# A change to a kernel

A Trainium2 kernel in Tile. Each change is traced through the code before it is run; then its result is given, and at the end why.

## The kernel

This version passes the check below.

~~~python
from contextlib import ExitStack
import concourse.bass as bass
import concourse.tile as tile
from concourse import mybir
from concourse.masks import make_identity
from concourse._compat import with_exitstack
F32 = mybir.dt.float32
BF16 = mybir.dt.bfloat16
I32 = mybir.dt.int32
U8 = mybir.dt.uint8
AF = mybir.ActivationFunctionType
ALU = mybir.AluOpType
AX = mybir.AxisListType
BIG = 2.0 ** 100
LN_EPS = 1e-5
COS_EPS = 1e-8
THRESHOLD = 0.1
SUM_MAX = 2.0 ** 60
class Weights:
    def __init__(self, nc, const, a):
        P, D, DH = 128, a["x"].shape[2], 64
        self.nc, self.const, self.a = nc, const, a
        self.ident = const.tile([P, P], F32, name="ident")
        make_identity(nc, self.ident)
        self.wm, self.bm = self.load_w("map_wT", "wm"), self.load_b("map_b", "bm")
        self.gt = const.tile([P, P], F32, name="gt")
        nc.vector.memset(self.gt, 0.0)
        for j in range(2):
            nc.scalar.dma_start(out=self.gt[j * DH:(j + 1) * DH, j * DH:(j + 1) * DH], in_=a["gcn_WT"])
        self.gb = const.tile([P, D // P], F32, name="gb")
        nc.scalar.dma_start(out=self.gb, in_=a["gcn_map_b"].rearrange("(c p) -> p c", p=P))
        self.ident_b = const.tile([P, P], BF16, name="ident_b")
        nc.vector.tensor_copy(self.ident_b, self.ident)
        self.ones = const.tile([P, DH], F32, name="ones")
        nc.vector.memset(self.ones, 1.0)
        self.blk32 = const.tile([P, 32], F32, name="blk32")
        nc.vector.memset(self.blk32, 0.0)
        self.sel = const.tile([P, 2, P], F32, name="sel")
        for j in range(2):
            nc.vector.memset(self.blk32[j * DH:(j + 1) * DH, j * 16:(j + 1) * 16], 1.0)
            for k in range(2):
                r = 32 * k + 16 * j
                nc.vector.tensor_add(self.sel[:, k, j * DH:(j + 1) * DH], self.ident[:, r:r + 1].to_broadcast([P, DH]),
                                     self.ident[:, r + DH:r + DH + 1].to_broadcast([P, DH]))
        self.wc = const.tile([P, D // P, D], F32, name="wc")
        self.bc = const.tile([P, D], F32, name="bc")
    def load_w(self, key, name):
        ap = self.a[key]
        t = self.const.tile([128, ap.shape[0] // 128, ap.shape[1]], F32, name=name)
        self.nc.gpsimd.dma_start(out=t, in_=ap.rearrange("(c p) f -> p c f", p=128))
        return t
    def load_seven(self, key, name):
        ap = self.a[key]
        half = ap.shape[0] // 2
        t = self.const.tile([128, 7, half // 128, half], F32, name=name)
        for n, (i, j) in enumerate(((0, 0), (1, 0), (1, 1), (0, 1))):
            block = ap[i * half:(i + 1) * half, j * half:(j + 1) * half]
            self.nc.gpsimd.dma_start(out=t[:, n], in_=block.rearrange("(c p) f -> p c f", p=128))
        return t
    def finish_seven(self, t):
        sub = self.nc.vector.tensor_sub
        sub(t[:, 5], t[:, 2], t[:, 3])
        sub(t[:, 3], t[:, 3], t[:, 0])
        sub(t[:, 4], t[:, 2], t[:, 3])
        sub(t[:, 6], t[:, 1], t[:, 4])
    def load_b(self, key, name):
        ap = self.a[key]
        t = self.const.tile([128, ap.shape[0] // 128], F32, name=name)
        self.nc.scalar.dma_start(out=t, in_=ap.rearrange("(c p) -> p c", p=128))
        return t
    def load_rest(self):
        self.wq, self.bq = self.load_seven("q_wT", "wq"), self.load_b("q_b", "bq")
        self.wk, self.bk = self.load_seven("k_wT", "wk"), self.load_b("k_b", "bk")
        self.wv1 = self.load_w("Wv", "wv1")
        self.wq1, self.wk1 = self.load_w("Wq", "wq1"), self.load_w("Wk", "wk1")
        self.wo1 = self.load_w("Wo", "wo1")
        bo = self.a["bo"]
        self.bo_b = self.const.tile([128, bo.shape[0]], F32, name="bo_b")
        self.nc.gpsimd.dma_start(out=self.bo_b, in_=bass.AP(tensor=bo.tensor, offset=bo.offset,
                                                            ap=[[0, 128], [1, bo.shape[0]]]))
    def load_folded(self, gws):
        gw = self.a["gcn_map_w"].rearrange("(c p) f -> p c f", p=128)
        for k, t in enumerate(gws):
            self.nc.gpsimd.dma_start(out=t, in_=gw[:, 2 * k:2 * k + 2, :])
    def fold(self, gws, gbb, bank):
        nc, P = self.nc, 128
        NKC = self.wc.shape[1]
        nc.vector.tensor_copy(gbb, self.gb[:, :, None].to_broadcast([P, NKC, P]))
        p = bank("p_bc", [P, NKC * P])
        for k in range(NKC):
            nc.tensor.matmul(p[:, k * P:(k + 1) * P], gbb[:, k, :], self.gt, start=True, stop=True)
        nc.vector.tensor_copy(self.bc, p)
        for c in range(NKC):
            p = bank(f"p_wc{c}", [P, NKC * P])
            for k in range(NKC):
                nc.tensor.matmul(p[:, k * P:(k + 1) * P], gws[k // 2][:, k % 2, c * P:(c + 1) * P], self.gt,
                                 start=True, stop=True)
            nc.vector.tensor_copy(self.wc[:, c, :], p)
@with_exitstack
def fast_path(ctx, tc, a, w, chk, out):
    nc = tc.nc
    x, adj = a["x"], a["adj"]
    B, S, D = x.shape
    P, DH = 128, 64
    H0, NKC = D // DH, D // P
    INNER = a["Wq"].shape[1]
    NIC = INNER // P
    NT = S // P
    SCALE = DH ** -0.5
    io = ctx.enter_context(tc.tile_pool(name="io", bufs=4))
    sb2 = ctx.enter_context(tc.tile_pool(name="sb2", bufs=2))
    sb1 = ctx.enter_context(tc.tile_pool(name="sb1", bufs=1))
    small = ctx.enter_context(tc.tile_pool(name="small", bufs=4))
    ring = ctx.enter_context(tc.tile_pool(name="ring", bufs=8, space=bass.MemoryType.PSUM))
    x_t = x.rearrange("b (t p) d -> b p t d", p=P)
    adj_t = adj.rearrange("b (t p) c -> b p t c", p=P)
    out_t = out.rearrange("b (t p) d -> b p t d", p=P)
    def bank(name, shape=(P, 2, S), dtype=F32):
        return ring.tile(list(shape), dtype, tag="bank", name=name)
    class Graph:
        pass
    def load(i):
        g = Graph()
        g.i, g.last, g.q, g.d = i, i == B - 1, {}, {}
        g.xs = io.tile([P, NT, D], F32, tag="xs", name=f"xs{i}")
        nc.sync.dma_start(out=g.xs, in_=x_t[i])
        g.ad = io.tile([P, NT, S], U8, tag="ad", name=f"ad{i}", bufs=3)
        nc.sync.dma_start(out=g.ad, in_=adj_t[i])
        return g
    def moments(g, tag):
        st = small.tile([P, NT, 6], F32, tag="st", name=f"st{tag}")
        g.mv = small.tile([P, NT, 2], F32, tag="mv", name=f"mv{tag}")
        for t in range(NT):
            nc.vector.bn_stats(st[:, t, :], g.xs[:, t, :])
            nc.vector.bn_aggr(g.mv[:, t, :], st[:, t, :])
        g.rs = small.tile([P, NT], F32, tag="rs", name=f"rs{tag}")
        nc.vector.tensor_scalar_add(g.rs, g.mv[:, :, 1], LN_EPS)
    def deviations(g):
        nc.scalar.activation(g.rs, g.rs, AF.Sqrt)
        nc.vector.reciprocal(g.rs, g.rs)
    def normalized(g, tag):
        g.xn = []
        for t in range(NT):
            xn = sb2.tile([P, D], F32, tag="xn", name=f"xn{tag}_{t}")
            nc.vector.tensor_scalar(xn, g.xs[:, t, :], g.mv[:, t, 0:1], g.rs[:, t:t + 1],
                                    op0=ALU.subtract, op1=ALU.mult)
            g.xn.append(xn)
    def turned(g, tag):
        hT = sb1.tile([P, NKC, S], F32, tag="hT", name=f"hT{tag}")
        for t, xn in enumerate(g.xn):
            p = bank(f"p_t{tag}_{t}", [P, NKC, P])
            for c in range(NKC):
                nc.tensor.transpose(p[:, c, :], xn[:, c * P:(c + 1) * P], w.ident)
            nc.scalar.activation(hT[:, :, t * P:(t + 1) * P], p, AF.Relu)
        return hT
    def features_first(wt, src, ms, name):
        p = bank(name)
        nk = wt.shape[1]
        for n, m in enumerate(ms):
            for c in range(nk):
                nc.tensor.matmul(p[:, n, :], wt[:, c, m * P:(m + 1) * P], src[:, c, :],
                                 start=(c == 0), stop=(c == nk - 1))
        return p
    HC = NKC // 2
    def left_factors(src, name):
        a = [src[:, HC * k:HC * (k + 1), t * P:(t + 1) * P] for t in range(2) for k in range(2)]
        ss = sb1.tile([P, 4, HC, P], F32, tag="wide", name=f"ss{name}")
        nc.gpsimd.tensor_add(ss[:, 0], a[2], a[3])
        nc.gpsimd.tensor_sub(ss[:, 1], ss[:, 0], a[0])
        nc.gpsimd.tensor_sub(ss[:, 2], a[0], a[2])
        nc.gpsimd.tensor_sub(ss[:, 3], a[1], ss[:, 1])
        return a + [ss[:, k] for k in range(4)]
    def seven_products(left, wt, bias, dst, name):
        a11, a12, a21, a22, s1, s2, s3, s4 = left
        pa = bank(f"{name}_a", [P, 2, HC, P])
        pb = bank(f"{name}_b", [P, 2, HC, P])
        pc = bank(f"{name}_c", [P, HC, P])
        opened = set()
        def product(p, region, block, src):
            for f in range(HC):
                for c in range(HC):
                    nc.tensor.matmul(region[:, f, :], wt[:, block, c, f * P:(f + 1) * P], src[:, c, :],
                                     start=p not in opened, stop=True, skip_group_check=True)
                    opened.add(p)
        def biased(region, features, what, bufs=2):
            t = sb1.tile([P, HC, P], F32, tag=f"u{what}", name=f"u{what}{name}", bufs=bufs)
            for f in range(HC):
                m = HC * features + f
                nc.scalar.activation(t[:, f, :], region[:, f, :], AF.Identity, bias=bias[:, m:m + 1])
            return t
        def out(tokens, features, x, y):
            nc.vector.tensor_add(dst[:, HC * features:HC * (features + 1), tokens * P:(tokens + 1) * P], x, y)
        product("a", pa[:, 0], 1, a12)
        p2 = biased(pa[:, 0], 0, 2, bufs=1)
        product("a", pa[:, 1], 0, a11)
        out(0, 0, pa[:, 1], p2)
        yield
        product("c", pc, 6, a22)
        p4 = biased(pc, 0, 4)
        yield
        product("b", pb[:, 0], 3, s1)
        p5 = biased(pb[:, 0], 1, 5)
        product("b", pb[:, 1], 2, s4)
        yield
        product("a", pa[:, 1], 4, s2)
        u4 = sb1.tile([P, HC, P], F32, tag="uu", name=f"uu{name}")
        nc.vector.tensor_add(u4, pa[:, 1], p5)
        out(0, 1, pb[:, 1], u4)
        yield
        product("a", pa[:, 1], 5, s3)
        out(1, 1, pa[:, 1], p5)
        out(1, 0, pa[:, 1], p4)
    def edges(g):
        g.adb = sb1.tile([P, NT, S], BF16, tag="adb", name=f"adb{g.i}")
        nc.gpsimd.tensor_copy(g.adb, g.ad)
        g.keep = small.tile([P, NT], F32, tag="keep", name=f"keep{g.i}")
        nc.gpsimd.tensor_scalar(g.keep, g.ad[:, :, 0], -1.0, 1.0, op0=ALU.mult, op1=ALU.add)
    def masks(g):
        pa = bank(f"p_a{g.i}", [P, NT, S], BF16)
        for j in range(NT):
            for t in range(NT):
                nc.tensor.transpose(pa[:, j, t * P:(t + 1) * P], g.adb[:, t, j * P:(j + 1) * P], w.ident_b)
        g.mask0 = sb2.tile([P, NT * S], BF16, tag="mask0", name=f"mask0_{g.i}")
        g.mask1 = sb2.tile([P, NT * S], BF16, tag="mask1", name=f"mask1_{g.i}", bufs=3)
        paf = pa.rearrange("p j q -> p (j q)")
        nc.scalar.copy(g.mask1, paf)
        nc.scalar.activation(g.mask0, paf, AF.Copy, scale=-1.0, bias=1.0)
    def mapped(g):
        g.mT = sb1.tile([P, NKC, S], F32, tag="mT", name=f"mT{g.i}")
        g.sq = []
        for n in range(NKC // 2):
            p = features_first(w.wm, g.hT, (2 * n, 2 * n + 1), f"p_m{g.i}_{n}")
            for m in (2 * n, 2 * n + 1):
                nc.vector.tensor_scalar_add(g.mT[:, m, :], p[:, m - 2 * n, :], w.bm[:, m:m + 1])
            sq = sb2.tile([P, 2, S], F32, tag="sq", name=f"sq{g.i}_{n}")
            nc.scalar.activation(sq, g.mT[:, 2 * n:2 * n + 2, :], AF.Square)
            g.sq.append(sq)
        g.left = left_factors(g.mT, f"q{g.i}")
    def messages(g, t):
        if t == 0:
            g.sem = sb1.tile([P, NT, D], F32, tag="sem", name=f"sem{g.i}")
        p = bank(f"p_s{g.i}_{t}", [P, D])
        for c in range(NKC):
            nc.tensor.matmul(p, g.hT[:, c, t * P:(t + 1) * P], w.wc[:, c, :], start=(c == 0), stop=(c == NKC - 1))
        nc.vector.tensor_add(g.sem[:, t, :], p, w.bc)
    def norms(g):
        p = bank(f"p_n{g.i}", [P, S])
        for c in range(NKC):
            nc.tensor.matmul(p[32 * c:32 * (c + 1), :], w.blk32, g.sq[c // 2][:, c % 2, :], start=True, stop=True)
        return p
    def lengths(g, p):
        g.rn = sb1.tile([P, S], F32, tag="rn", name=f"rn{g.i}")
        nc.vector.tensor_scalar_max(g.rn, p, COS_EPS * COS_EPS)
    def spread(g):
        ps = [bank(f"p_b{g.i}_{h}") for h in range(2)]
        for k in range(2):
            for h in range(2):
                r = slice(h * DH, (h + 1) * DH)
                nc.tensor.matmul(ps[h][:, k, :], w.sel[r, k, :], g.rn[r, :], start=True, stop=True)
        g.nT = sb1.tile([P, NKC, S], F32, tag="nT", name=f"nT{g.i}")
        for h in range(2):
            c = slice(2 * h, 2 * h + 2)
            nc.vector.tensor_mul(g.nT[:, c, :], g.mT[:, c, :], ps[h])
    def queries_and_keys(g):
        g.qT = sb1.tile([P, NKC, S], F32, tag="qT", name=f"qT{g.i}")
        g.kT = sb1.tile([P, NKC, S], F32, tag="kT", name=f"kT{g.i}")
        q = seven_products(g.left, w.wq, w.bq, g.qT, f"p_q{g.i}")
        k = seven_products(g.left, w.wk, w.bk, g.kT, f"p_k{g.i}")
        for step in (q, k, q, q, k, q, k, k, q, k):
            next(step, None)
    def products(rows, cols, c, name):
        ps = [bank(f"{name}_{s}", [P, NT, S]) for s in range(2)]
        for j in range(NT):
            for s in range(2):
                h = slice(s * DH, (s + 1) * DH)
                nc.tensor.matmul(ps[s][:, j, :], rows[h, c, j * P:(j + 1) * P], cols[h, c, :], start=True, stop=True)
        return ps
    def exps(ps, mask, name):
        e = sb2.tile([P, 2, NT * S], F32, tag="e", name=f"e{name}", bufs=6)
        for s, p in enumerate(ps):
            nc.scalar.activation(e[:, s, :], p.rearrange("p j q -> p (j q)"), AF.Exp, scale=SCALE)
        nc.vector.tensor_mul(e, e, mask[:, None, :].to_broadcast([P, 2, NT * S]))
        return e
    def far(ps, e, name):
        q = sb2.tile([P, 2, NT * S], F32, tag="a", name=f"a{name}", bufs=4)
        for s, p in enumerate(ps):
            nc.vector.scalar_tensor_tensor(q[:, s, :], p.rearrange("p j q -> p (j q)"), THRESHOLD, e[:, s, :],
                                           op0=ALU.is_gt, op1=ALU.mult)
        return q
    def halves(e, name):
        d = sb2.tile([P, 2, S], F32, tag="d", name=f"d{name}", bufs=6)
        nc.gpsimd.tensor_add(d, e[:, :, :S], e[:, :, S:])
        return d
    def weighed(av, n, vs, q, h0):
        for j in range(NT):
            for s in range(2):
                nc.tensor.matmul(av[s * DH:(s + 1) * DH, n, :], vs[:, j, (h0 + s) * DH:(h0 + s + 1) * DH],
                                 q[:, s, j * S:(j + 1) * S], start=(j == 0), stop=(j == NT - 1))
    def far_off(g, c, co):
        g.q[c] = far(co, g.e[c], f"{g.i}_{c}")
        if not g.last:
            nc.gpsimd.tensor_add(g.e[c], g.e[c], g.q[c])
            g.d[c] = halves(g.e[c], f"0_{g.i}_{c}")
    def values(g, n):
        av = bank(f"av{g.i}_{n}")
        for c in (2 * n, 2 * n + 1):
            weighed(av, c - 2 * n, g.sem, g.q[c], 2 * c)
        nc.scalar.activation(g.avs[:, 2 * n:2 * n + 2, :], av, AF.Relu)
    def sums(g):
        sm = bank(f"sm{g.i}")
        for n in range(2):
            for k in range(4):
                c, s = 2 * n + k // 2, k % 2
                if g.last:
                    parts = [t[:, s, j * S:(j + 1) * S] for t in (g.e[c], g.q[c]) for j in range(NT)]
                else:
                    parts = [g.d[c][:, s, :]]
                for m, part in enumerate(parts):
                    nc.tensor.matmul(sm[32 * k:32 * (k + 1), n, :], w.ones[:, :32], part,
                                     start=(m == 0), stop=(m == len(parts) - 1))
        nc.scalar.activation(g.sms, sm, AF.Copy, accum_out=chk[:, g.i, 0:1])
    def sums_back(g):
        rt = bank(f"rt{g.i}", [P, NT, 2, P])
        for t in range(NT):
            for n in range(2):
                nc.tensor.transpose(rt[:, t, n, :], g.sms[:, n, t * P:(t + 1) * P], w.ident)
        r = small.tile([P, NT * H0], F32, tag="r", name=f"r{g.i}")
        nc.vector.reciprocal(r, rt.rearrange("p t n (k r) -> p (t n k) r", r=32)[:, :, 0])
        rc = small.tile([P, NT * H0], F32, tag="rc", name=f"rc{g.i}")
        nc.scalar.activation(rc, r, AF.Copy, accum_out=chk[:, g.i, 1:2])
        g.rk = small.tile([P, NT, H0], F32, tag="rk", name=f"rk{g.i}")
        for t in range(NT):
            nc.vector.tensor_scalar_mul(g.rk[:, t, :], r[:, t * H0:(t + 1) * H0], g.keep[:, t:t + 1])
    def heads_back(g):
        for t in range(NT):
            p = bank(f"p_l{g.i}_{t}", [P, NKC, P])
            for c in range(NKC):
                nc.tensor.transpose(p[:, c, :], g.avs[:, c, t * P:(t + 1) * P], w.ident)
            o = sb2.tile([P, H0, DH], F32, tag="o", name=f"o{g.i}_{t}")
            nc.vector.tensor_mul(o, p.rearrange("p c (h d) -> p (c h) d", d=DH),
                                 g.rk[:, t, :, None].to_broadcast([P, H0, DH]))
            nc.gpsimd.tensor_add(g.xs[:, t, :], g.xs[:, t, :], o.rearrange("p h d -> p (h d)"))
    def values1(b):
        av = bank(f"av1_{b.i}")
        for c in range(NIC):
            weighed(av, c, b.v, b.e1[c], 2 * c)
        b.avs1 = sb1.tile([P, NIC, S], F32, tag="avs1", name=f"avs1_{b.i}")
        nc.scalar.copy(b.avs1, av)
    def sums1(b):
        zb = bank(f"zb{b.i}")
        for c in range(NIC):
            for s in range(2):
                parts = [b.e1[c][:, s, j * S:(j + 1) * S] for j in range(NT)] if b.last else [b.d1[c][:, s, :]]
                for m, part in enumerate(parts):
                    nc.tensor.matmul(zb[s * DH:(s + 1) * DH, c, :], w.ones, part,
                                     start=(m == 0), stop=(m == len(parts) - 1))
        b.z = sb1.tile([P, NIC, S], F32, tag="z", name=f"z{b.i}")
        nc.scalar.activation(b.z, zb, AF.Copy, accum_out=chk[:, b.i, 2:3])
    def divided(b):
        rz = b.rz = sb1.tile([P, NIC, S], F32, tag="rz", name=f"rz{b.i}")
        nc.vector.reciprocal(rz, b.z)
        b.oT = sb1.tile([P, NIC, S], F32, tag="oT", name=f"oT{b.i}")
        nc.vector.tensor_mul(b.oT, b.avs1, rz)
    def result(b, t):
        p = bank(f"p_o{b.i}_{t}", [P, D])
        for c in range(NIC):
            nc.tensor.matmul(p, b.oT[:, c, t * P:(t + 1) * P], w.wo1[:, c, :], start=(c == 0), stop=(c == NIC - 1))
        nc.vector.tensor_add(b.xs[:, t, :], p, b.xs[:, t, :])
    def period(i):
        g = graphs.get(i) if i < B else None
        b, nx, n2 = graphs.get(i - 1), graphs.get(i + 1), graphs.get(i + 2)
        if g:
            spread(g)
            g.e = [exps(products(g.kT, g.qT, c, f"sc0_{i}_{c}"), g.mask0, f"0_{i}_{c}") for c in range(NKC)]
        if nx:
            mapped(nx)
        co, sc = {}, {}
        for c in range(NKC):
            if g:
                co[c] = products(g.nT, g.nT, c, f"co{i}_{c}")
            if b and c == 1:
                sc = [products(b.k1T, b.q1T, k, f"sc1_{b.i}_{k}") for k in range(NIC)]
            if g and c < 2:
                far_off(g, c, co[c])
        if b:
            b.e1 = [exps(sc[k], b.mask1, f"1_{b.i}_{k}") for k in range(NIC)]
            if not b.last:
                b.d1 = [halves(b.e1[k], f"1_{b.i}_{k}") for k in range(NIC)]
        if g:
            far_off(g, 2, co[2])
            far_off(g, 3, co[3])
        if nx:
            queries_and_keys(nx)
        if n2:
            edges(n2)
            moments(n2, f"0_{n2.i}")
        if b:
            values1(b)
            sums1(b)
            divided(b)
        if g:
            g.avs = sb1.tile([P, NKC, S], F32, tag="wide", name=f"avs{i}")
            g.sms = sb1.tile([P, 2, S], F32, tag="sms", name=f"sms{i}")
            values(g, 0)
            values(g, 1)
            sums(g)
        if nx:
            p_n = norms(nx)
        if b:
            nc.scalar.activation(b.z, b.rz, AF.Copy, accum_out=chk[:, b.i, 3:4])
        if b:
            result(b, 0)
        if g:
            sums_back(g)
            heads_back(g)
        if nx:
            lengths(nx, p_n)
            messages(nx, 0)
        if g:
            moments(g, f"1_{i}")
            deviations(g)
        if n2:
            deviations(n2)
        if g:
            normalized(g, f"1_{i}")
        if nx:
            nc.scalar.activation(nx.rn, nx.rn, AF.Sqrt)
            nc.vector.reciprocal(nx.rn, nx.rn)
            messages(nx, 1)
        if g:
            hT = turned(g, f"1_{i}")
            for t in range(NT):
                nc.gpsimd.tensor_add(g.xs[:, t, :], g.xs[:, t, :], w.bo_b)
        if n2:
            normalized(n2, f"0_{n2.i}")
        if b:
            result(b, 1)
            nc.sync.dma_start(out=out_t[b.i], in_=b.xs)
        if i + 3 < B:
            graphs[i + 3] = load(i + 3)
        if g:
            g.v = sb1.tile([P, NT, INNER], F32, tag="v", name=f"v{i}")
            p = bank(f"p_v{i}", [P, NT, INNER])
            for t in range(NT):
                for c in range(NKC):
                    nc.tensor.matmul(p[:, t, :], hT[:, c, t * P:(t + 1) * P], w.wv1[:, c, :],
                                     start=(c == 0), stop=(c == NKC - 1))
            nc.scalar.copy(g.v, p)
            g.q1T = sb1.tile([P, NIC, S], F32, tag="q1T", name=f"q1T{i}")
            g.k1T = sb1.tile([P, NIC, S], F32, tag="k1T", name=f"k1T{i}")
            nc.scalar.copy(g.q1T, features_first(w.wq1, hT, range(NIC), f"p_q1{i}"))
            nc.scalar.copy(g.k1T, features_first(w.wk1, hT, range(NIC), f"p_k1{i}"))
        if n2:
            masks(n2)
            n2.hT = turned(n2, f"0_{n2.i}")
    with tc.manual_schedule():
        graphs = {0: load(0)}
        gws = [sb2.tile([P, 2, D], F32, tag="e", name=f"gw{k}", bufs=6) for k in range(2)]
        w.load_folded(gws)
        graphs.update({n: load(n) for n in range(1, min(3, B))})
        w.load_rest()
        def first(n):
            edges(graphs[n])
            moments(graphs[n], f"0_{n}")
            deviations(graphs[n])
            normalized(graphs[n], f"0_{n}")
            masks(graphs[n])
            graphs[n].hT = turned(graphs[n], f"0_{n}")
        first(0)
        g = graphs[0]
        mapped(g)
        w.fold(gws, sb2.tile([P, NKC, P], F32, tag="o", name="gbb"), bank)
        for t in (w.wq, w.wk):
            w.finish_seven(t)
        p_n = norms(g)
        lengths(g, p_n)
        nc.scalar.activation(g.rn, g.rn, AF.Sqrt)
        nc.vector.reciprocal(g.rn, g.rn)
        messages(g, 0)
        messages(g, 1)
        queries_and_keys(g)
        if B > 1:
            first(1)
        for i in range(B + 1):
            period(i)
@with_exitstack
def general_path(ctx, tc, a, w, out):
    nc = tc.nc
    x, adj = a["x"], a["adj"]
    B, S, D = x.shape
    P, DH = 128, 64
    H0, NKC = D // DH, D // P
    INNER = a["Wq"].shape[1]
    H1, NIC = INNER // DH, INNER // P
    NT = S // P
    SCALE = DH ** -0.5
    one = ctx.enter_context(tc.tile_pool(name="gone", bufs=1))
    wq = one.tile([P, NKC, D], F32, tag="gwq", name="gwq")
    nc.sync.dma_start(out=wq, in_=a["q_wT"].rearrange("(c p) f -> p c f", p=P))
    wk = one.tile([P, NKC, D], F32, tag="gwk", name="gwk")
    nc.sync.dma_start(out=wk, in_=a["k_wT"].rearrange("(c p) f -> p c f", p=P))
    two = ctx.enter_context(tc.tile_pool(name="gtwo", bufs=2))
    small = ctx.enter_context(tc.tile_pool(name="gsmall", bufs=4))
    ps2 = ctx.enter_context(tc.tile_pool(name="gps2", bufs=2, space=bass.MemoryType.PSUM))
    ps1 = ctx.enter_context(tc.tile_pool(name="gps1", bufs=4, space=bass.MemoryType.PSUM))
    blk = one.tile([P, P], F32, tag="gblk", name="gblk")
    nc.vector.memset(blk, 0.0)
    for j in range(P // DH):
        nc.vector.memset(blk[j * DH:(j + 1) * DH, j * DH:(j + 1) * DH], 1.0)
    x_t = x.rearrange("b (t p) d -> p (b t) d", p=P)
    adj_t = adj.rearrange("b (t p) c -> p (b t) c", p=P)
    out_t = out.rearrange("b (t p) d -> p (b t) d", p=P)
    def bank(name, shape):
        return ps1.tile(shape, F32, tag="gbank", name=name)
    def norm_relu_T(xs, tag):
        hT = one.tile([P, NKC, S], F32, tag="ghT", name=f"ghT{tag}")
        for t in range(NT):
            st = small.tile([P, 6], F32, tag="gst", name=f"gst{tag}_{t}")
            mv = small.tile([P, 2], F32, tag="gmv", name=f"gmv{tag}_{t}")
            rs = small.tile([P, 1], F32, tag="grs", name=f"grs{tag}_{t}")
            nc.vector.bn_stats(st, xs[:, t, :])
            nc.vector.bn_aggr(mv, st)
            nc.vector.tensor_scalar_add(rs, mv[:, 1:2], LN_EPS)
            nc.scalar.activation(rs, rs, AF.Sqrt)
            nc.vector.reciprocal(rs, rs)
            xn = two.tile([P, D], F32, tag="gxn", name=f"gxn{tag}_{t}")
            nc.vector.tensor_scalar(xn, xs[:, t, :], mv[:, 0:1], rs, op0=ALU.subtract, op1=ALU.mult)
            p = bank(f"gp_t{tag}_{t}", [P, NKC, P])
            for c in range(NKC):
                nc.tensor.transpose(p[:, c, :], xn[:, c * P:(c + 1) * P], w.ident)
            nc.scalar.activation(hT[:, :, t * P:(t + 1) * P], p, AF.Relu)
        return hT
    def features_first(wt, src, m, name):
        p = bank(name, [P, S])
        nk = wt.shape[1]
        for c in range(nk):
            nc.tensor.matmul(p, wt[:, c, m * P:(m + 1) * P], src[:, c, :], start=(c == 0), stop=(c == nk - 1))
        return p
    def tokens_first(wt, src, t, name):
        nk, width = wt.shape[1], wt.shape[2]
        p = bank(name, [P, width])
        for c in range(nk):
            nc.tensor.matmul(p, src[:, c, t * P:(t + 1) * P], wt[:, c, :], start=(c == 0), stop=(c == nk - 1))
        return p
    def exp_scores(neg, qT, kT, t, c0, name, sums=None):
        sc = ps2.tile([P, 2, 2, S], F32, tag="gsc", name=f"gsc{name}")
        for s in range(2):
            nc.tensor.matmul(sc[:, s], w.ident_b, neg[:, t:t + 1, :].to_broadcast([P, 2, S]),
                             start=True, stop=False)
        for i in range(2):
            for s in range(2):
                nc.tensor.matmul(sc[:, s, i, :], qT[s * DH:(s + 1) * DH, c0 + i, t * P:(t + 1) * P],
                                 kT[s * DH:(s + 1) * DH, c0 + i, :], start=False, stop=(i == 1))
        mx = small.tile([P, 2, 2], F32, tag="gmx", name=f"gmx{name}")
        nc.vector.tensor_reduce(mx, sc, AX.X, ALU.max)
        nc.vector.tensor_scalar_mul(mx, mx, -SCALE)
        e = two.tile([P, 2, 2, S], F32, tag="ge", name=f"ge{name}")
        for s in range(2):
            for i in range(2):
                j = 2 * i + s
                nc.scalar.activation(e[:, s, i, :], sc[:, s, i, :], AF.Exp, bias=mx[:, s, i:i + 1], scale=SCALE,
                                     accum_out=None if sums is None else sums[:, j:j + 1])
        return e
    def mix(e, v, h0, name):
        eT = two.tile([P, 2, 2, NT, P], F32, tag="geT", name=f"geT{name}")
        for s in range(2):
            p = bank(f"gp_eT{name}_{s}", [P, 2, NT, P])
            for i in range(2):
                for k in range(NT):
                    nc.tensor.transpose(p[:, i, k, :], e[:, s, i, k * P:(k + 1) * P], w.ident)
            nc.vector.tensor_copy(eT[:, s], p)
        av = bank(f"gp_av{name}", [P, 4, DH + 1])
        for i in range(2):
            for s in range(2):
                j = 2 * i + s
                for k in range(NT):
                    nc.tensor.matmul(av[:, j, :], eT[:, s, i, k, :], v[:, k, h0 + j, :],
                                     start=(k == 0), stop=(k == NT - 1))
        return av
    with tc.For_i(0, B) as b:
        xs = one.tile([P, NT, D], F32, tag="gxs", name="gxs")
        nc.sync.dma_start(out=xs, in_=x_t[:, bass.ds(b * NT, NT), :])
        ad = one.tile([P, NT, S], U8, tag="gad", name="gad")
        nc.sync.dma_start(out=ad, in_=adj_t[:, bass.ds(b * NT, NT), :])
        neg0 = one.tile([P, NT, S], BF16, tag="gneg0", name="gneg0")
        nc.gpsimd.tensor_scalar(neg0, ad, -BIG, 0.0, op0=ALU.mult, op1=ALU.add)
        neg1 = one.tile([P, NT, S], BF16, tag="gneg1", name="gneg1")
        nc.gpsimd.tensor_scalar(neg1, ad, -1.0, BIG, op0=ALU.add, op1=ALU.mult)
        keep = one.tile([P, NT], F32, tag="gkeep", name="gkeep")
        nc.gpsimd.tensor_scalar(keep, ad[:, :, 0], -1.0, 1.0, op0=ALU.mult, op1=ALU.add)
        hT = norm_relu_T(xs, "0")
        mT = one.tile([P, NKC, S], F32, tag="gmT", name="gmT")
        nT = one.tile([P, NKC, S], F32, tag="gnT", name="gnT")
        for m in range(NKC):
            p = features_first(w.wm, hT, m, f"gp_m{m}")
            nc.vector.tensor_scalar_add(mT[:, m, :], p, w.bm[:, m:m + 1])
        sem = one.tile([P, NT, H0, DH + 1], F32, tag="gsem", name="gsem")
        nc.gpsimd.memset(sem[:, :, :, DH:], 1.0)
        for t in range(NT):
            p = tokens_first(w.wc, hT, t, f"gp_s{t}")
            nc.vector.tensor_add(sem[:, t, :, :DH], p.rearrange("p (h d) -> p h d", d=DH),
                                 w.bc.rearrange("p (h d) -> p h d", d=DH))
        for m in range(NKC):
            sq = two.tile([P, S], F32, tag="gsq", name=f"gsq{m}")
            nc.gpsimd.tensor_mul(sq, mT[:, m, :], mT[:, m, :])
            p = bank(f"gp_n{m}", [P, S])
            nc.tensor.matmul(p, blk, sq, start=True, stop=True)
            rn = two.tile([P, S], F32, tag="grn", name=f"grn{m}")
            nc.vector.tensor_scalar_max(rn, p, COS_EPS * COS_EPS)
            nc.scalar.activation(rn, rn, AF.Sqrt)
            nc.vector.reciprocal(rn, rn)
            nc.gpsimd.tensor_mul(nT[:, m, :], mT[:, m, :], rn)
        qT = one.tile([P, NKC, S], F32, tag="gqT", name="gqT")
        kT = one.tile([P, NKC, S], F32, tag="gkT", name="gkT")
        for m in range(NKC):
            p = features_first(wq, mT, m, f"gp_q{m}")
            nc.scalar.activation(qT[:, m, :], p, AF.Identity, bias=w.bq[:, m:m + 1])
            p = features_first(wk, mT, m, f"gp_k{m}")
            nc.vector.tensor_scalar_add(kT[:, m, :], p, w.bk[:, m:m + 1])
        for t in range(NT):
            for g in range(H0 // 4):
                name = f"0_{t}_{g}"
                zs = small.tile([P, 4], F32, tag="gzs", name=f"gzs{name}")
                e = exp_scores(neg0, qT, kT, t, 2 * g, name, sums=zs)
                co = ps2.tile([P, 2, 2, S], F32, tag="gsc", name=f"gco{name}")
                for c in range(2):
                    for s in range(2):
                        nc.tensor.matmul(co[:, s, c, :],
                                         nT[s * DH:(s + 1) * DH, 2 * g + c, t * P:(t + 1) * P],
                                         nT[s * DH:(s + 1) * DH, 2 * g + c, :], start=True, stop=True)
                nc.vector.scalar_tensor_tensor(e, co, THRESHOLD, e, op0=ALU.is_gt, op1=ALU.mult)
                av = mix(e, sem, 4 * g, name)
                r = small.tile([P, 4], F32, tag="gr", name=f"gr{name}")
                nc.vector.scalar_tensor_tensor(r, av[:, :, DH], keep[:, t:t + 1], zs, op0=ALU.mult, op1=ALU.add)
                nc.vector.reciprocal(r, r)
                nc.vector.tensor_scalar_mul(r, r, keep[:, t:t + 1])
                o = two.tile([P, 4, DH], F32, tag="go", name=f"go{name}")
                nc.vector.scalar_tensor_tensor(o, av[:, :, :DH], 0.0, r[:, :, None].to_broadcast([P, 4, DH]),
                                               op0=ALU.max, op1=ALU.mult)
                xg = xs[:, t, g * 4 * DH:(g + 1) * 4 * DH]
                nc.gpsimd.tensor_add(xg, xg, o.rearrange("p h d -> p (h d)"))
        hT = norm_relu_T(xs, "1")
        for t in range(NT):
            nc.gpsimd.tensor_add(xs[:, t, :], xs[:, t, :], w.bo_b)
        q1T = one.tile([P, NIC, S], F32, tag="gq1T", name="gq1T")
        k1T = one.tile([P, NIC, S], F32, tag="gk1T", name="gk1T")
        for m in range(NIC):
            nc.scalar.copy(q1T[:, m, :], features_first(w.wq1, hT, m, f"gp_q1{m}"))
            nc.vector.tensor_copy(k1T[:, m, :], features_first(w.wk1, hT, m, f"gp_k1{m}"))
        v = one.tile([P, NT, H1, DH + 1], F32, tag="gv", name="gv")
        nc.gpsimd.memset(v[:, :, :, DH:], 1.0)
        for t in range(NT):
            p = tokens_first(w.wv1, hT, t, f"gp_v{t}")
            nc.scalar.copy(v[:, t, :, :DH], p.rearrange("p (h d) -> p h d", d=DH))
        for t in range(NT):
            name = f"1_{t}"
            e = exp_scores(neg1, q1T, k1T, t, 0, name)
            av = mix(e, v, 0, name)
            r = small.tile([P, 4], F32, tag="gr", name=f"gr{name}")
            nc.vector.reciprocal(r, av[:, :, DH])
            o = two.tile([P, 4, DH], F32, tag="go", name=f"go{name}")
            nc.vector.tensor_mul(o, av[:, :, :DH], r[:, :, None].to_broadcast([P, 4, DH]))
            of = o.rearrange("p h d -> p (h d)")
            p = bank(f"gp_oT{name}", [P, NIC, P])
            for c in range(NIC):
                nc.tensor.transpose(p[:, c, :], of[:, c * P:(c + 1) * P], w.ident)
            oT = two.tile([P, NIC, P], F32, tag="goT", name=f"goT{name}")
            nc.scalar.copy(oT, p)
            p = bank(f"gp_o{name}", [P, D])
            for c in range(NIC):
                nc.tensor.matmul(p, oT[:, c, :], w.wo1[:, c, :], start=(c == 0), stop=(c == NIC - 1))
            y = two.tile([P, D], F32, tag="gy", name=f"gy{name}")
            nc.vector.tensor_add(y, p, xs[:, t, :])
            nc.sync.dma_start(out=out_t[:, bass.ds(b * NT + t, 1), :], in_=y[:, None, :])
@with_exitstack
def two_layer_kernel(
    ctx: ExitStack,
    tc: tile.TileContext,
    x: bass.AP,
    adj: bass.AP,
    map_wT: bass.AP,
    map_b: bass.AP,
    q_wT: bass.AP,
    q_b: bass.AP,
    k_wT: bass.AP,
    k_b: bass.AP,
    gcn_map_w: bass.AP,
    gcn_map_b: bass.AP,
    gcn_WT: bass.AP,
    Wq: bass.AP,
    Wk: bass.AP,
    Wv: bass.AP,
    Wo: bass.AP,
    bo: bass.AP,
    out: bass.AP,
):
    nc = tc.nc
    a = dict(x=x, adj=adj, map_wT=map_wT, map_b=map_b, q_wT=q_wT, q_b=q_b, k_wT=k_wT, k_b=k_b,
             gcn_map_w=gcn_map_w, gcn_map_b=gcn_map_b, gcn_WT=gcn_WT, Wq=Wq, Wk=Wk, Wv=Wv, Wo=Wo, bo=bo)
    P = 128
    const = ctx.enter_context(tc.tile_pool(name="const", bufs=1))
    w = Weights(nc, const, a)
    B = x.shape[0]
    chk = const.tile([P, B, 4], F32, name="chk")
    nc.vector.memset(chk, 0.0)
    fast_path(tc, a, w, chk, out)
    bad = const.tile([1, 1], I32, name="bad")
    with tc.tile_pool(name="fps", bufs=1, space=bass.MemoryType.PSUM) as psum:
        nc.vector.tensor_single_scalar(chk, chk, SUM_MAX, op=ALU.is_le)
        ok = const.tile([P, 1], F32, name="ok")
        nc.vector.tensor_reduce(ok, chk, AX.XY, ALU.min)
        p = psum.tile([1, P], F32, name="p_ok")
        nc.tensor.transpose(p, ok, w.ident)
        low = const.tile([1, 1], F32, name="low")
        nc.vector.tensor_reduce(low, p, AX.X, ALU.min)
        nc.vector.tensor_scalar(bad, low, -1.0, 1.0, op0=ALU.mult, op1=ALU.add)
    with tc.If(nc.values_load(bad[0:1, 0:1]) > 0):
        general_path(tc, a, w, out)
_INS = ["x", "adj", "L0_gnn_map_w", "L0_gnn_map_b", "L0_gnn_q_w", "L0_gnn_q_b", "L0_gnn_k_w", "L0_gnn_k_b",
        "L0_gnn_gcn_map_w", "L0_gnn_gcn_map_b", "L0_gnn_gcn_W", "L1_gnn_Wq", "L1_gnn_Wk", "L1_gnn_Wv",
        "L1_gnn_Wo", "L1_gnn_bo"]
_TRANSPOSED = {"L0_gnn_map_w", "L0_gnn_q_w", "L0_gnn_k_w", "L0_gnn_gcn_W"}
def kernel(**inputs):
    import numpy as _np
    import concourse.bacc as _bacc
    import concourse.tile as _tile
    from concourse import mybir as _mybir
    from concourse.bass_utils import run_bass_kernel_spmd as _run
    nc = _bacc.Bacc("TRN2", target_bir_lowering=False, num_devices=1)
    arrays, args = {}, []
    for name in _INS:
        a = _np.asarray(inputs[name])
        a = _np.ascontiguousarray(a.T if name in _TRANSPOSED else a)
        arrays[f"in_{name}_dram"] = a
        args.append(nc.dram_tensor(f"in_{name}_dram", a.shape, _mybir.dt.from_np(a.dtype), kind="ExternalInput").ap())
    o = nc.dram_tensor("out_0_dram", inputs["x"].shape, _mybir.dt.float32, kind="ExternalOutput").ap()
    with _tile.TileContext(nc) as tc:
        two_layer_kernel(tc, *args, o)
    r = _run(nc, [arrays], core_ids=[0])
    return r.results[0]["out_0_dram"]
~~~

## The check

Each version is built for the chip and then run in the instruction-level simulator with its race detector on. The run must end, and the outputs must be finite and agree with the reference within bounds. A version can fail by a data race, a semaphore race, a deadlock, NaN or inf, wrong values, a read of memory that it has not written, or a refusal by the build. The simulator fills memory that was never written with NaN and refuses most reads of bytes that still belong to an earlier tile. Tile gives a tile its slot at its first write; tiles of one tag take their slots in the order in which the code first writes them, while other ready work may be reordered; a deadlock over slots is found when the kernel is built.

## Change 1, to the kernel above

~~~diff
--- before.py
+++ after.py
@@ -121,7 +121,7 @@
         pass
     def load(i):
         g = Graph()
-        g.i, g.last, g.q, g.d = i, i == B - 1, {}, {}
+        g.i, g.last, g.e, g.d = i, i == B - 1, {}, {}
         g.xs = io.tile([P, NT, D], F32, tag="xs", name=f"xs{i}")
         nc.sync.dma_start(out=g.xs, in_=x_t[i])
         g.ad = io.tile([P, NT, S], U8, tag="ad", name=f"ad{i}", bufs=3)
@@ -146,7 +146,7 @@
                                     op0=ALU.subtract, op1=ALU.mult)
             g.xn.append(xn)
     def turned(g, tag):
-        hT = sb1.tile([P, NKC, S], F32, tag="hT", name=f"hT{tag}")
+        hT = sb2.tile([P, NKC, S], F32, tag="hT", name=f"hT{tag}")
         for t, xn in enumerate(g.xn):
             p = bank(f"p_t{tag}_{t}", [P, NKC, P])
             for c in range(NKC):
@@ -172,9 +172,6 @@
         return a + [ss[:, k] for k in range(4)]
     def seven_products(left, wt, bias, dst, name):
         a11, a12, a21, a22, s1, s2, s3, s4 = left
-        pa = bank(f"{name}_a", [P, 2, HC, P])
-        pb = bank(f"{name}_b", [P, 2, HC, P])
-        pc = bank(f"{name}_c", [P, HC, P])
         opened = set()
         def product(p, region, block, src):
             for f in range(HC):
@@ -182,34 +179,35 @@
                     nc.tensor.matmul(region[:, f, :], wt[:, block, c, f * P:(f + 1) * P], src[:, c, :],
                                      start=p not in opened, stop=True, skip_group_check=True)
                     opened.add(p)
-        def biased(region, features, what, bufs=2):
-            t = sb1.tile([P, HC, P], F32, tag=f"u{what}", name=f"u{what}{name}", bufs=bufs)
+        def biased(region, features, what):
+            t = sb2.tile([P, HC, P], F32, tag=f"u{what}", name=f"u{what}{name}")
             for f in range(HC):
                 m = HC * features + f
                 nc.scalar.activation(t[:, f, :], region[:, f, :], AF.Identity, bias=bias[:, m:m + 1])
             return t
         def out(tokens, features, x, y):
             nc.vector.tensor_add(dst[:, HC * features:HC * (features + 1), tokens * P:(tokens + 1) * P], x, y)
-        product("a", pa[:, 0], 1, a12)
-        p2 = biased(pa[:, 0], 0, 2, bufs=1)
-        product("a", pa[:, 1], 0, a11)
-        out(0, 0, pa[:, 1], p2)
+        p24 = bank(f"{name}_24", [P, 2, HC, P])
+        product("24", p24[:, 0], 1, a12)
+        product("24", p24[:, 1], 6, a22)
+        p2 = biased(p24[:, 0], 0, 2)
+        p4 = biased(p24[:, 1], 0, 4)
         yield
-        product("c", pc, 6, a22)
-        p4 = biased(pc, 0, 4)
+        pz = bank(f"{name}_z", [P, HC, P])
+        product("z", pz, 0, a11)
+        out(0, 0, pz, p2)
+        p53 = bank(f"{name}_53", [P, 2, HC, P])
+        product("53", p53[:, 0], 3, s1)
+        product("53", p53[:, 1], 2, s4)
+        p5 = biased(p53[:, 0], 1, 5)
+        product("z", pz, 4, s2)
+        u4 = sb2.tile([P, HC, P], F32, tag="uu", name=f"uu{name}")
+        nc.vector.tensor_add(u4, pz, p5)
+        out(0, 1, p53[:, 1], u4)
         yield
-        product("b", pb[:, 0], 3, s1)
-        p5 = biased(pb[:, 0], 1, 5)
-        product("b", pb[:, 1], 2, s4)
-        yield
-        product("a", pa[:, 1], 4, s2)
-        u4 = sb1.tile([P, HC, P], F32, tag="uu", name=f"uu{name}")
-        nc.vector.tensor_add(u4, pa[:, 1], p5)
-        out(0, 1, pb[:, 1], u4)
-        yield
-        product("a", pa[:, 1], 5, s3)
-        out(1, 1, pa[:, 1], p5)
-        out(1, 0, pa[:, 1], p4)
+        product("z", pz, 5, s3)
+        out(1, 1, pz, p5)
+        out(1, 0, pz, p4)
     def edges(g):
         g.adb = sb1.tile([P, NT, S], BF16, tag="adb", name=f"adb{g.i}")
         nc.gpsimd.tensor_copy(g.adb, g.ad)
@@ -238,7 +236,7 @@
         g.left = left_factors(g.mT, f"q{g.i}")
     def messages(g, t):
         if t == 0:
-            g.sem = sb1.tile([P, NT, D], F32, tag="sem", name=f"sem{g.i}")
+            g.sem = sb2.tile([P, NT, D], F32, tag="sem", name=f"sem{g.i}")
         p = bank(f"p_s{g.i}_{t}", [P, D])
         for c in range(NKC):
             nc.tensor.matmul(p, g.hT[:, c, t * P:(t + 1) * P], w.wc[:, c, :], start=(c == 0), stop=(c == NKC - 1))
@@ -261,13 +259,12 @@
         for h in range(2):
             c = slice(2 * h, 2 * h + 2)
             nc.vector.tensor_mul(g.nT[:, c, :], g.mT[:, c, :], ps[h])
-    def queries_and_keys(g):
+    def queries(g):
         g.qT = sb1.tile([P, NKC, S], F32, tag="qT", name=f"qT{g.i}")
+        return seven_products(g.left, w.wq, w.bq, g.qT, f"p_q{g.i}")
+    def keys(g):
         g.kT = sb1.tile([P, NKC, S], F32, tag="kT", name=f"kT{g.i}")
-        q = seven_products(g.left, w.wq, w.bq, g.qT, f"p_q{g.i}")
-        k = seven_products(g.left, w.wk, w.bk, g.kT, f"p_k{g.i}")
-        for step in (q, k, q, q, k, q, k, k, q, k):
-            next(step, None)
+        return seven_products(g.left, w.wk, w.bk, g.kT, f"p_k{g.i}")
     def products(rows, cols, c, name):
         ps = [bank(f"{name}_{s}", [P, NT, S]) for s in range(2)]
         for j in range(NT):
@@ -281,12 +278,10 @@
             nc.scalar.activation(e[:, s, :], p.rearrange("p j q -> p (j q)"), AF.Exp, scale=SCALE)
         nc.vector.tensor_mul(e, e, mask[:, None, :].to_broadcast([P, 2, NT * S]))
         return e
-    def far(ps, e, name):
-        q = sb2.tile([P, 2, NT * S], F32, tag="a", name=f"a{name}", bufs=4)
+    def far(ps, e):
         for s, p in enumerate(ps):
-            nc.vector.scalar_tensor_tensor(q[:, s, :], p.rearrange("p j q -> p (j q)"), THRESHOLD, e[:, s, :],
+            nc.vector.scalar_tensor_tensor(e[:, s, :], p.rearrange("p j q -> p (j q)"), THRESHOLD, e[:, s, :],
                                            op0=ALU.is_gt, op1=ALU.mult)
-        return q
     def halves(e, name):
         d = sb2.tile([P, 2, S], F32, tag="d", name=f"d{name}", bufs=6)
         nc.gpsimd.tensor_add(d, e[:, :, :S], e[:, :, S:])
@@ -297,24 +292,23 @@
                 nc.tensor.matmul(av[s * DH:(s + 1) * DH, n, :], vs[:, j, (h0 + s) * DH:(h0 + s + 1) * DH],
                                  q[:, s, j * S:(j + 1) * S], start=(j == 0), stop=(j == NT - 1))
     def far_off(g, c, co):
-        g.q[c] = far(co, g.e[c], f"{g.i}_{c}")
+        far(co, g.e[c])
         if not g.last:
-            nc.gpsimd.tensor_add(g.e[c], g.e[c], g.q[c])
-            g.d[c] = halves(g.e[c], f"0_{g.i}_{c}")
+            for j in range(NT):
+                nc.gpsimd.tensor_add(g.d[c], g.d[c], g.e[c][:, :, j * S:(j + 1) * S])
     def values(g, n):
         av = bank(f"av{g.i}_{n}")
         for c in (2 * n, 2 * n + 1):
-            weighed(av, c - 2 * n, g.sem, g.q[c], 2 * c)
+            weighed(av, c - 2 * n, g.sem, g.e[c], 2 * c)
         nc.scalar.activation(g.avs[:, 2 * n:2 * n + 2, :], av, AF.Relu)
     def sums(g):
         sm = bank(f"sm{g.i}")
         for n in range(2):
             for k in range(4):
                 c, s = 2 * n + k // 2, k % 2
+                parts = [g.d[c][:, s, :]]
                 if g.last:
-                    parts = [t[:, s, j * S:(j + 1) * S] for t in (g.e[c], g.q[c]) for j in range(NT)]
-                else:
-                    parts = [g.d[c][:, s, :]]
+                    parts += [g.e[c][:, s, j * S:(j + 1) * S] for j in range(NT)]
                 for m, part in enumerate(parts):
                     nc.tensor.matmul(sm[32 * k:32 * (k + 1), n, :], w.ones[:, :32], part,
                                      start=(m == 0), stop=(m == len(parts) - 1))
@@ -371,7 +365,9 @@
         b, nx, n2 = graphs.get(i - 1), graphs.get(i + 1), graphs.get(i + 2)
         if g:
             spread(g)
-            g.e = [exps(products(g.kT, g.qT, c, f"sc0_{i}_{c}"), g.mask0, f"0_{i}_{c}") for c in range(NKC)]
+            for c in range(NKC):
+                g.e[c] = exps(products(g.kT, g.qT, c, f"sc0_{i}_{c}"), g.mask0, f"0_{i}_{c}")
+                g.d[c] = halves(g.e[c], f"0_{i}_{c}")
         if nx:
             mapped(nx)
         co, sc = {}, {}
@@ -390,7 +386,12 @@
             far_off(g, 2, co[2])
             far_off(g, 3, co[3])
         if nx:
-            queries_and_keys(nx)
+            messages(nx, 0)
+            q = queries(nx)
+            next(q)
+            next(q)
+            messages(nx, 1)
+            next(q, None)
         if n2:
             edges(n2)
             moments(n2, f"0_{n2.i}")
@@ -406,16 +407,20 @@
             sums(g)
         if nx:
             p_n = norms(nx)
+            k = keys(nx)
+            next(k)
         if b:
             nc.scalar.activation(b.z, b.rz, AF.Copy, accum_out=chk[:, b.i, 3:4])
-        if b:
-            result(b, 0)
         if g:
             sums_back(g)
             heads_back(g)
         if nx:
+            next(k)
             lengths(nx, p_n)
-            messages(nx, 0)
+        if b:
+            result(b, 0)
+        if nx:
+            next(k, None)
         if g:
             moments(g, f"1_{i}")
             deviations(g)
@@ -426,7 +431,6 @@
         if nx:
             nc.scalar.activation(nx.rn, nx.rn, AF.Sqrt)
             nc.vector.reciprocal(nx.rn, nx.rn)
-            messages(nx, 1)
         if g:
             hT = turned(g, f"1_{i}")
             for t in range(NT):
@@ -478,7 +482,9 @@
         nc.vector.reciprocal(g.rn, g.rn)
         messages(g, 0)
         messages(g, 1)
-        queries_and_keys(g)
+        q, k = queries(g), keys(g)
+        for step in (q, k, q, k, q, k):
+            next(step, None)
         if B > 1:
             first(1)
         for i in range(B + 1):
~~~

### Trace

1. The diff, in order.
- `load`: `g.q` becomes `g.e = {}`.
- `turned`: tag `hT` moves from `sb1` (1 slot) to `sb2` (2 slots).
- `seven_products`: banks regrouped as `p24`, `pz`, `p53`; three stages with two yields instead of five; tags `u2`, `u4`, `u5`, `uu` all in `sb2`.
- `messages`: tag `sem` moves to `sb2`.
- `queries_and_keys` splits into `queries` and `keys`, each returning a generator.
- `far` writes into `e`; tag `a` (4 slots) disappears.
- `far_off` and `sums`: `g.d` comes from the unmasked exps and is then accumulated; the last graph adds parts from `e`.
- `period`: fills `g.e` and `g.d`; `messages(nx, 0)` and `messages(nx, 1)` move around the query stages; the key stages move past `values(g)`, `norms`, `sums_back` and `heads_back`; `result(b, 0)` moves later.
- Prologue: stages interleaved `(q, k, q, k, q, k)`.

2. Space. With S=256 and D=512, `hT` grows by 4*256*4 = 4096 bytes per partition and `sem` by 2*512*4 = 4096. `u2` and `uu` each gain a 1024-byte slot. Tag `a` gave up 4 slots of 2*512*4 = 4096, or 16384 bytes. The net is 6144 bytes less, so space closes.

3. In-place `far`. `nc.vector.scalar_tensor_tensor(e[:, s, :], p..., THRESHOLD, e[:, s, :], ...)` has one PSUM tensor input and one SBUF input, which fits the limit of one PSUM input for VectorE given in the Trainium skill's PSUM page. Output and input coincide element by element with the same pattern. `halves` reads the old `e` on gpsimd earlier in the code, and Tile orders that read before the overwrite. Legal.

4. Do the sums keep their value? Before, the denominator was the halves of `e + q`. Now `g.d[c]` starts as the halves of `e`, and `for j in range(NT)` adds both halves of the masked `e`: the same total. In the last graph, `parts` is `d` plus two halves of the masked `e`, three parts with start on m=0 and stop on m=2. Same total again. `values` reads `g.e[c]`, which is now what `g.q[c]` was.

5. Slots of `e` and `d`. A period takes four `e` for g and two for b out of six; `values`, `sums`, `values1` and `sums1` read them in the same period, before the next period's first `exps`. `d` has the same count, with g's four now taken earlier. The two `gw` tiles are finished by `fold`. No wait points forward here.

6. Accumulation flags in `seven_products`. The first matmul into each bank has start, through `p not in opened`; all others have start False. For `p24`, region 0 f=0 c=0 clears the bank's bits; the first matmul into each other column range finds clear bits and overwrites, later ones add. `pz` holds product 0, then adds 4, then 5, as `pa[:, 1]` did. `out(0, 0, pz, p2)` reads before product 4 writes, and Tile keeps the order. `p53` holds 3 and 2 in separate regions. The algebra stands: output (0,1) is p53[1] + pz + p5, (1,1) is pz + p5, (1,0) is pz + p4.

7. Stage count. Two yields make three `next` calls; `next(q)`, `next(q)`, `next(q, None)` finishes q, and likewise k. No StopIteration escapes. The prologue also calls each three times.

8. `hT`, `sem` and moved `messages`. `messages(nx, 0)` reads `nx.hT`, written by `turned(n2, ...)` a period earlier or by `first(1)`. `nx.sem` is written before `values(g)` reads `g.sem`, so two live `sem` tiles are needed, and `sb2` gives two. Closed.

9. Tag `wide`. Two lines share it with one slot: `ss = sb1.tile([P, 4, HC, P], F32, tag="wide", ...)` in `left_factors`, and `g.avs = sb1.tile([P, NKC, S], F32, tag="wide", ...)` in `period`. Neither is changed. Before, the last readers of `ss` for nx (the products on s1 to s4) sat in `queries_and_keys(nx)`, ahead of `values(g, 0)`. Now key stages 2 and 3 come after it. Question: can `avs` get the slot while the keys still need `ss`?

10. Period 0 with B > 1, g = graph 0, nx = graph 1. `mapped(nx)` writes `ss` for q1 and takes the only `wide` slot. `queries(nx)` reads it. Then `values(g, 0)` runs `nc.scalar.activation(g.avs[:, 0:2, :], av, AF.Relu)`, the first write of `avs`. That needs every reader of `ss` to be done, including `product("53", p53[:, 0], 3, s1)`, `product("53", p53[:, 1], 2, s4)`, `product("z", pz, 4, s2)` and `product("z", pz, 5, s3)` of the keys. Key stage 1 uses only `a12` and `a22` of `mT`, so it frees nothing.

11. Can key stage 2 run before `avs` exists? Its code stands after `sums_back(g)` and `heads_back(g)`. `heads_back` does `nc.tensor.transpose(p[:, c, :], g.avs[:, c, ...], w.ident)` into `p_l0_0` and `p_l0_1`. In code order on TensorE these transposes precede the key products of stage 2 and wait for `avs`. So `avs` waits for the key products, and they stand behind transposes that wait for `avs`. `sums_back` blocks too: its `rt` transposes read `g.sms`, written by ScalarE after the stuck Relu.

12. Could reordering of ready work break it? The region runs under `tc.manual_schedule()`, whose body is not printed, so the freest case is tested. `pz` and `p53` of the keys carry tag `bank`, as do `p_l0_0` and `p_l0_1`. Tiles of one tag are first written in code order: `p_l0_0` before `p_l0_1` before the key `pz`. The first write of `p_l0_0` is the transpose reading `avs`. So the key `pz` cannot be first written until `avs` is, even with free PSUM slots and even if ScalarE passes over the stuck Relu. The products on s1 and s4 write `p53`, allocated after `pz`, so they cannot go early either. The cycle is avs, p_l0_0, pz, p53, ss released, avs. It holds on any schedule.

13. Does a smaller B avoid it? With B = 1 there is no nx and no cycle. The value of B is not printed; the three-deep loads, the `range(B + 1)` pipeline and the separate `last` case point to B above 1. Then period 0 already meets it.

14. Other PSUM lifetimes. `p_n` lives across the key `p24`, `rt`, two `p_l`, `pz` and `p53`: seven tiles at most, within eight. `pz` of the keys spans `p53` and `p_o`. The query `pz` spans `p53` and one `p_s`. No second cycle comes from the ring.

15. Weighing. Arithmetic, flags, space and the other tags close. The one fault is the single `wide` slot: moving key stages 2 and 3 past `heads_back` keeps `ss` alive over `avs`. An overwrite of live bytes is not the expected form, since Tile makes `avs` wait for the release of `ss`; that wait has no end. The forecast is a deadlock over slots, found when the kernel is built.

Verdict before the run: it deadlocks (chance of passing: 4 in 100).

### Result

The version deadlocked.

~~~text
DeadlockException: Deadlock detected!
Tile avs0_616 (needed by I-627, InstActivation from kernel.py::303) is waiting for a slot of tag 'wide' of pool 'sb1' (bufs=1); all of that tag's slots are held by ssq1_499.
If the tiles on a line above must be live at the same time, raise bufs= for their tag or give some of them another tag.
  line 743, in kernel: with _tile.TileContext(nc) as tc:
~~~

## Trying a fix

Steps 9 to 11 found this fault: avs0_616, whose first write is the Relu I-627, waits for the single slot of tag 'wide' in pool 'sb1', held by ssq1_499. Both must be live together, so avs needs its own slot; naming it apart keeps the moved key stages.

~~~diff
--- before.py
+++ after.py
@@ -401,5 +401,5 @@
             divided(b)
         if g:
-            g.avs = sb1.tile([P, NKC, S], F32, tag="wide", name=f"avs{i}")
+            g.avs = sb1.tile([P, NKC, S], F32, tag="avs", name=f"avs{i}")
             g.sms = sb1.tile([P, 2, S], F32, tag="sms", name=f"sms{i}")
             values(g, 0)
~~~

With its own slot, avs waits only for the previous period's heads_back, and ss only for the previous period's key products; both stand earlier on TensorE. The new slot takes 4096 bytes per partition out of the 6144 that the change freed, so 2048 remain. The PSUM ring peaks at eight held banks around co and sc, as before. A second slot cycle hidden by the first is the remaining risk, and none was found. Chance of passing: 90 in 100.

The patched version passed the check.

The run confirms that a separate slot for `avs` ends the deadlock, and no second fault shows; the patched version was not run on a chip. The patch cures the fault, adds no order, and gives up only 4096 bytes per partition. No other tiles share `wide`.

The forecast's "ss only for the previous period's key products" is false: the query products read `ss` too, and in period 0 its slot waits for the prologue's products.

## Why change 1 failed

The deciding rule is the stated one: Tile gives a tile its slot at its first write, and tiles of one tag are first written in code order. With one slot, the readers of `ss` must therefore not stand behind work that needs `avs`.

Before the change, `queries_and_keys(nx)` stood ahead of `values(g, 0)`, and the next `mapped(nx)` came after `heads_back(g)`, so the two uses never overlapped.

On a chip. The build stops while the instructions are being ordered, so no program exists and nothing reaches a chip.

The trace in hindsight. The forecast was right, and by the real cause. Steps 9 to 12 decided it.

Step 1 has two false details. The first: "the key stages move past `values(g)`, `norms`, `sums_back` and `heads_back`". All three follow `values(g)` and `norms`, but the first `next(k)` precedes `sums_back(g)`; only two pass the last two. The second: "`g.d` comes from the unmasked exps". `exps` has already multiplied `e` by `g.mask0` when `halves` reads it; only the threshold of `far` is still to come, and that is what step 4 calls masked.

Step 13 inferred B above 1 from the code's shape; the `ssq1` in the message settles that a graph 1 exists. Step 12 named the unprinted body of `tc.manual_schedule()` but argued from the stated first-write rule. The findings of steps 6 and 14 on accumulation flags and the `bank` ring are borne out for the check by the patched version, which keeps those lines.

To carry over. When a change moves the last readers of a tile later, list every other tile of its pool and tag, and look for one whose first write stands before those readers while all bufs slots of the tag are held; with bufs=1 any such tile counts. If there is one, check whether the readers stand behind instructions that need it, through a shared PSUM tag included.
